# A change to a kernel

A Trainium2 kernel in raw Bass. Each change is traced through the code before it is run; then its result is given, and at the end why.

## The inputs

From the reference program:

~~~python
kernel_name = 'mk_conv_attn_hybrid_d2_conv_nchw384_r4_ec6125'
~~~

The reference program's inputs, by name, type and shape:

~~~text
x: float32 [16, 96, 16, 16]
L0_conv_weight_coord: float32 [1, 4, 2]
L0_conv_radius: float32 [1, 4, 1, 1]
L0_conv_weights: float32 [1, 96, 4]
L1_attn_w_attn: float32 [96, 288]
L1_attn_w_proj: float32 [96, 96]
L1_ffn_W1: float32 [384, 96]
L1_ffn_b1: float32 [384]
L1_ffn_W2: float32 [96, 384]
L1_ffn_b2: float32 [96]
~~~

## The kernel

This version passes the check below. Parts that the changes do not touch are left out, as marked.

~~~python
from contextlib import ExitStack
import numpy as np
import concourse.bass as bass
from concourse import mybir
F32 = mybir.dt.float32
BF16 = mybir.dt.bfloat16
ALU = mybir.AluOpType
ACT = mybir.ActivationFunctionType
AX = mybir.AxisListType
ds = bass.ds
P = 128
B, C, SIDE = 16, 96, 16
T = SIDE * SIDE
NT = T // P
HEADS = 6
HD = C // HEADS
KSIZE = 11
POINTS = 4
PAIRS = B // 2
HID = 4 * C
HC = HID // P
QGROUPS = 5
# ... lines 23 to 26 left out
W1_ROWS = HID // QGROUPS
W2_ROWS = C // QGROUPS
GN_EPS, LN_EPS, Q_EPS, QB = 1e-5, 1e-5, 1e-5, 128.0
NEG = -1e30
SLOTS = [(0, 0), (0, 1), (0, 2), (1, 0), (1, 1), (2, 0)]
KROWS = len(SLOTS) * HD
LN2_COLS = [slice(0, (QGROUPS - 1) * GB * NT), slice((QGROUPS - 1) * GB * NT, QGROUPS * GB * NT)]
RING = 4
# ... lines 35 to 59 left out
def build(nc, x, weight_coord, radius, conv_w, w_attn, w_proj, w1, b1, w2, b2, const, out):
    x_v = x.rearrange("b c h w -> c b (h w)")
    out_v = out.rearrange("b c h w -> c b (h w)")
    with ExitStack() as ctx:
        def sb(name, shape, dt=F32):
            return ctx.enter_context(nc.sbuf_tensor(name, shape, dt))
# ... lines 66 to 69 left out
        tok = sb("tok", [P, B, NT, C])
# ... lines 71 to 79 left out
        ident = sb("ident", [P, P])
# ... lines 81 to 83 left out
        ones = sb("ones", [P, P])
# ... lines 85 to 101 left out
        qr_ring = sb("qr_ring", [P, 2, N_ROPE])
        rest_ring = sb("rest_ring", [C, 2, 2, T])
        parts = sb("parts", [P, B * 3 * 2 * T], BF16)
        v_all = sb("v_all", [P, B, NT, C])
        stack = sb("stack", [P, RING, HEADS, 2, T], BF16)
        x_all = stack[0:C, :, :, :, :].rearrange("p r h s n -> p (r h s n)").bitcast(F32)[:, 0:B * T]
# ... lines 108 to 115 stand in the diff
        ot_ring = sb("ot_ring", [C, 2, T])
        ln2_st = sb("ln2_st", [P, B * NT, 6])
        ln2_mean = sb("ln2_mean", [P, B * NT])
        ln2_tmp = sb("ln2_tmp", [P, 3, B * NT])
        ln2_var = sb("ln2_var", [P, B * NT])
        ln2_rstd = sb("ln2_rstd", [P, B * NT])
        w1_in = sb("w1_in", [P, HC, C])
        w1_b = sb("w1_b", [C, HID])
        w2_in = sb("w2_in", [C, HID])
        w2_b = sb("w2_b", [P, HC, C])
        w_sum = sb("w_sum", [P, 2, QGROUPS])
        w_mean = sb("w_mean", [P, 2, QGROUPS])
        b1_s = sb("b1_s", [P, HC])
        b2_s = sb("b2_s", [C, 1])
        x2_ring = sb("x2_ring", [P, 2, GB * NT, C])
        amax1 = sb("amax1", [P, 2 * HC])
# ... lines 132 to 138 left out
        n_y1 = 2 * HC * HALF
# ... lines 140 to 145 left out
        bank = ctx.enter_context(nc.psum_tensor("bank", [P, 8, 512], F32))
# ... lines 147 to 152 left out
        s_setup = sem("s_setup")
        s_id16 = sem("s_id16")
        s_vones = sem("s_vones")
# ... lines 156 to 168 left out
        s_wsum = sem("s_wsum")
        s_wps = sem("s_wps")
        s_wmean = sem("s_wmean")
        s_wcen = sem("s_wcen")
        s_wsign = sem("s_wsign")
        s_wready = sem("s_wready")
        s_xn = sem("s_xn")
        s_xnt = sem("s_xnt")
        s_xs = sem("s_xs")
        s_cv = sem("s_cv")
        s_tok = sem("s_tok")
# ... lines 180 to 185 left out
        s_lt = sem("s_lt")
        s_qkv = sem("s_qkv")
        s_qk = sem("s_qk")
        s_vc = sem("s_vc")
# ... lines 190 to 194 left out
        s_rest = sem("s_rest")
        s_p1 = sem("s_p1")
        s_p2 = sem("s_p2")
        s_stack = [sem(f"s_stack{i}") for i in range(RING)]
        s_mrow = [sem(f"s_mrow{i}") for i in range(RING)]
        s_sq = sem("s_sq")
        s_max = sem("s_max")
        s_mt = sem("s_mt")
        s_mtc = sem("s_mtc")
# ... lines 204 to 212 left out
        s_ont = sem("s_ont")
        s_ontc = sem("s_ontc")
        s_proj = sem("s_proj")
        s_res = sem("s_res")
        s_l2st = sem("s_l2st")
# ... lines 218 to 245 left out
        def wait(eng, semaphore, count):
            if isinstance(count, int) and count <= 0:
                return
            eng.wait_ge(semaphore, count)
        def wait_apart(eng, semaphore, count):
            if not isinstance(count, int):
# ... lines 252 to 267 stand in the diff
            sp.dma_start(cst[:], const).then_inc(s_small, 16)
            sp.dma_start(x_all[:, 0:4, :], x_v[:, 0:4, :]).then_inc(s_xall[0], 16)
            sp.dma_start(x_all[:, 8:12, :], x_v[:, 8:12, :]).then_inc(s_xall[2], 16)
            for k in range(2):
                sp.dma_start(x_ring[:, k, :, :], x_v[:, 2 * k:2 * k + 2, :]).then_inc(s_xr[k], 16)
            sp.dma_start(wa[:], w_attn).then_inc(s_weights, 16)
            sp.dma_start(wp[:], w_proj).then_inc(s_weights, 16)
            def load_x(i, n0):
                wait(sp, s_cv, n0 - 1 + 2 * i)
                b = 2 * n0 + 4 * i
                sp.dma_start(x_ring[:, n0 % 2, :, :], x_v[:, ds(b, 2), :]).then_inc(s_xr[n0 % 2], 16)
            with sp.Fori(0, PAIRS // 2 - 1) as i:
                for u in range(2):
                    load_x(i, 2 + u)
            sp.wait_ge(s_xn, PAIRS)
            def stack_image(i, n0):
                b, slot = n0 + RING * i, n0 % RING
                wait_apart(sp, s_p0, b + 1)
                wait(sp, s_p1, b + 1)
                wait(sp, s_p2, b + 1)
                wait(sp, s_sk, 3 * (b - RING + 1))
                for r, (kp, qp) in enumerate(SLOTS):
                    q_part = parts[0:C, ds((b * 6 + qp) * T, T)]
# ... lines 291 to 311 stand in the diff
                             out_ring[:, g % 2, :].rearrange("c (b n) -> c b n", b=GB)).then_inc(s_store[g % 2], 16)
            sp.wait_ge(s_out, QGROUPS + 1)
            sp.dma_start(out_v[:, B - 1, :], out_ring[:, 1, 0:T]).then_inc(s_store[1], 16)
            sp.wait_ge(s_store[0], 16 * 3)
            sp.wait_ge(s_store[1], 16 * 3)
        @block.gpsimd
        def _(pool):
            nc.gpsimd.memset(ident[:], 0.0)
# ... lines 320 to 322 left out
            nc.gpsimd.affine_select(out=ident[:], in_=ident[:], compare_op=ALU.not_equal, fill=1.0, base=0,
# ... lines 324 to 326 left out
            nc.gpsimd.memset(ones[:], 1.0).then_inc(s_setup, 1)
# ... lines 328 to 330 left out
            nc.gpsimd.memset(stack[KROWS:KROWS + 1, :, :, 1, :].rearrange("o r h n -> o (r h) n"), 1.0).then_inc(s_kones, 1)
            pool.wait_ge(s_kones, 1)
            nc.gpsimd.memset(v_ring[:], 1.0).then_inc(s_vones, 1)
            def rope(i, n0, u):
# ... lines 335 to 338 left out
                nc.gpsimd.tensor_tensor(rs_tmp[:].rearrange("p (n t) -> p n t", t=2), swapped,
                                        cst[:, O_SIN:O_SIN + N_ROPE].rearrange("p (n t) -> p n t", t=2),
                                        ALU.mult).then_inc(s_rsin, 1)
# ... lines 342 to 344 left out
                nc.gpsimd.tensor_tensor(qr_ring[:, u, :].rearrange("p (k d h) -> p k d h", h=HEADS, d=HD),
                                        rc_ring[:, u, :].rearrange("p (k h d) -> p k d h", h=HEADS, d=HD),
                                        rs_tmp[:].rearrange("p (k h d) -> p k d h", h=HEADS, d=HD),
                                        ALU.add).then_inc(s_rope, 1)
            def third(i, n0, u):
                b = 2 * (n0 + 2 * i) + u
                wait(pool, s_p1, b + 1)
                nc.gpsimd.tensor_tensor(parts_v[:, ds(2 * b, 2), 2, :], rest_ring[:, u], parts_v[:, ds(2 * b, 2), 1, :],
                                        ALU.subtract).then_inc(s_p2, 1)
            def step_a(i, n0):
                if 1 <= n0 <= PAIRS:
                    wait(pool, s_lnvar, n0 + 2 * i)
                    nc.gpsimd.tensor_tensor(ln_rstd[:, (n0 - 1) % 2, :], ln_var[:, (n0 - 1) % 2, :], mhalf[:, 0:4],
                                            ALU.pow).then_inc(s_lnrstd, 1)
                if 2 <= n0 <= PAIRS + 1:
                    rope(i, n0 - 2, 0)
                if n0 >= 3:
                    third(i, n0 - 3, 1)
                if 2 <= n0 <= PAIRS + 1:
                    rope(i, n0 - 2, 1)
                    third(i, n0 - 2, 0)
            run(pool, step_a, **A)
            def step_b(i, n0):
                if n0 >= B:
                    return
                for hp in range(3):
                    wait_apart(pool, s_exp, 3 * (n0 + RING * i) + hp + 1)
# ... lines 372 to 377 stand in the diff
                pool.wait_ge(s_l2var, k + 1)
                nc.gpsimd.tensor_tensor(ln2_rstd[:, cols], ln2_var[:, cols], mhalf[:, cols],
                                        ALU.pow).then_inc(s_l2rstd, 1)
            def second_norm(g):
                pool.wait_ge(s_l2rstd, 1 if g < QGROUPS - 1 else 2)
                wait(pool, s_x2t, 2 * (g - 1))
                cols = slice(GB * NT * g, GB * NT * (g + 1))
                t_g = tok[:, GB * g:GB * (g + 1), :, :].rearrange("p b t c -> p (b t) c")
                nc.gpsimd.tensor_tensor(x2_ring[:, g % 2], t_g, ln2_mean[:, cols].unsqueeze(2).broadcast_to(
                    [P, GB * NT, C]), ALU.subtract).then_inc(s_x2m, 1)
                pool.wait_ge(s_x2m, g + 1)
                nc.gpsimd.tensor_tensor(x2_ring[:, g % 2], x2_ring[:, g % 2], ln2_rstd[:, cols].unsqueeze(
                    2).broadcast_to([P, GB * NT, C]), ALU.mult).then_inc(s_x2, 1)
# ... lines 391 to 407 left out
        def _(act):
            act.dma_start(wc_bc[:], weight_coord.rearrange("o p k -> o (p k)").broadcast_to([P, POINTS * 2])).then_inc(s_small, 16)
            act.dma_start(rad_bc[:], radius.rearrange("o p a b -> o (p a b)").broadcast_to([P, POINTS])).then_inc(s_small, 16)
            act.dma_start(cw_bc[:].rearrange("p c k -> p (c k)"),
                          conv_w.rearrange("o c k -> o (c k)").broadcast_to([P, C * POINTS])).then_inc(s_small, 16)
# ... lines 413 to 423 left out
            nc.scalar.copy(w1_b[:], bank[0:C, 5, 0:HID]).then_inc(s_wcopy, 1)
            act.wait_ge(s_wtr, 2)
            nc.scalar.copy(w2_b[:].rearrange("p k c -> p (k c)"), bank[:, 7, 0:HC * C]).then_inc(s_wcopy, 1)
            def step_a(i, n0):
                j = n0 + 2 * i
                def qkv_out(q, u):
                    b = 2 * q + u
                    wait(act, s_qkv, b + 1)
                    wait(act, s_rope, b - 1)
                    nc.scalar.copy(qk_ring[:, u, :].rearrange("p (t c) -> p t c", t=NT),
                                   bank[:, 5:7, 0:2 * C]).then_inc(s_qk, 1)
                    nc.scalar.copy(v_all[:, ds(b, 1), :, :].rearrange("p o t c -> p (o t) c"),
                                   bank[:, 5:7, 2 * C:3 * C]).then_inc(s_vc, 1)
                def first_parts(u):
                    b = 2 * (j - 2) + u
                    wait(act, s_qkt, b + 1)
                    nc.scalar.copy(parts_v[:, ds(2 * b, 2), 0, :], bank[0:C, 7, :].rearrange("c (s n) -> c s n", s=2)).then_inc(s_p0, 1)
                if 2 <= n0 <= PAIRS + 1:
                    qkv_out(j - 2, 1)
                    first_parts(0)
                if 1 <= n0 <= PAIRS:
                    wait(act, s_xlt, j)
                    wait(act, s_qkv, 2 * j - 4)
                    nc.scalar.copy(lt_ring[:, (n0 - 1) % 2, :], bank[0:C, 4, :]).then_inc(s_lt, 1)
                if n0 < PAIRS:
                    act.wait_ge(s_cv, j + 1)
                    nc.scalar.copy(tok[:, ds(2 * j, 2), :, :],
                                   bank[:, 2 + n0 % 2, 0:NT * 2 * C].rearrange("p (t b c) -> p b t c", t=NT, b=2)
                                   ).then_inc(s_tok, 1)
                if 2 <= n0 <= PAIRS + 1:
                    first_parts(1)
# ... lines 455 to 474 stand in the diff
                    act.wait_ge(s_sk, 3 * b + hp + 1)
                    wait(act, s_pv, b - 1)
                    nc.scalar.activation(pt_ring[:, s, 2 * hp:2 * hp + 2, :], bank[:, 3:5, 0:T + P], ACT.Exp,
                                         scale=float(HD) ** -0.5).then_inc(s_exp, 1)
                if n0 < B:
                    exps(0)
# ... lines 481 to 498 stand in the diff
                    act.wait_ge(s_x2t, 2 * g + half + 1)
                    wait(act, s_f1, 2 * HC * (g - 1))
                    nc.scalar.copy(x2t_ring[:, g % 2, half * HALF:(half + 1) * HALF],
                                   bank[0:C, half, 0:HALF]).then_inc(s_x2c, 1)
            def hidden(g, r):
                act.wait_ge(s_f1, 2 * HC * g + r + 1)
                wait(act, s_h, 2 * (g - 1))
                nc.scalar.activation(y1_ring[:, g % 2, r * HALF:(r + 1) * HALF], bank[:, 2 + r % 2, 0:HALF],
                                     ACT.Identity, bias=b1_s[:, r % HC:r % HC + 1]).then_inc(s_y1, 1)
            def gelu(g, half):
                act.wait_ge(s_clip1, 2 * g + half + 1)
                wait(act, s_f2, 2 * (g - 1))
                cols = slice(half * HC * HALF, (half + 1) * HC * HALF)
# ... lines 512 to 520 left out
            for n in range(C_STEPS):
                for half in range(2):
                    if n < QGROUPS:
                        for r in range(half * HC, (half + 1) * HC):
# ... lines 525 to 532 left out
        def _(dve):
# ... lines 534 to 543 left out
            nc.vector.tensor_scalar(nrinv[:, 1, :], nrinv[:, 0, :], -1.0, None, ALU.mult).then_inc(s_rinv, 1)
            dve.wait_ge(s_rinv, 1)
            dve.wait_ge(s_grid, 2)
            for p in range(POINTS):
                nc.vector.tensor_scalar(grid_t[:, p, 0:SIDE], grid_t[:, p, 0:SIDE], nrinv[:, 1, p:p + 1], None,
                                        ALU.mult)
                nc.vector.tensor_scalar(grid_t[:, p, SIDE:N_GRID], grid_t[:, p, SIDE:N_GRID],
                                        nrinv[:, 1, p:p + 1], 1.0, ALU.mult, ALU.add).then_inc(s_grid2, 1)
            for p in range(POINTS):
# ... lines 553 to 555 left out
                nc.vector.tensor_tensor(toep[:, p].rearrange("p t y x -> p (t y) x"), gx, gy,
                                        ALU.add).then_inc(s_cone, 1)
            for b in range(B):
                if b % 4 == 0:
                    dve.wait_ge(s_xall[b // 4], 16)
                nc.vector.bn_stats(gn_st[:, b, :], x_all[:, b, :]).then_inc(s_gst, 1)
# ... lines 562 to 566 left out
            nc.vector.tensor_scalar(gn_mean[:], bank[0:C, 4, 0:B], 1.0 / GN_GROUP, None, ALU.mult).then_inc(s_gdve, 1)
            dve.wait_ge(s_gdve, 1)
            nc.vector.tensor_tensor(gn_tmp[:, 0, :], gn_mv[:, :, 0], gn_mean[:], ALU.subtract).then_inc(s_gdve, 1)
            dve.wait_ge(s_gdve, 2)
            nc.vector.tensor_tensor(gn_tmp[:, 1, :], gn_tmp[:, 0, :], gn_tmp[:, 0, :], ALU.mult).then_inc(s_rinv, 1)
            dve.wait_ge(s_rinv, 2)
            nc.vector.tensor_tensor(gn_tmp[:, 0, :], gn_tmp[:, 1, :], gn_mv[:, :, 1], ALU.add).then_inc(s_gdve, 1)
            dve.wait_ge(s_gps, 2)
            nc.vector.tensor_scalar(gn_tmp[:, 2, :], bank[0:C, 4, B:2 * B], 1.0 / GN_GROUP, GN_EPS, ALU.mult,
                                    ALU.add).then_inc(s_gdve, 1)
            dve.wait_ge(s_setup, 1)
            nc.vector.tensor_copy(mask16[:], mask[:])
            nc.vector.tensor_copy(ident16[:], ident[:]).then_inc(s_id16, 1)
# ... lines 580 to 589 left out
            def weigh(i, n0):
# ... lines 591 to 597 left out
                last.then_inc(s_xs, 1)
# ... lines 599 to 602 left out
            nc.vector.tensor_reduce(w_sum[0:C, 0, :], w1_b[:, 0:QGROUPS * W1_ROWS].rearrange(
                "c (g r) -> c g r", g=QGROUPS), op=ALU.add, axis=AX.X).then_inc(s_wsum, 1)
            dve.wait_ge(s_wcopy, 2)
            nc.vector.tensor_reduce(w_sum[:, 1, :], w2_b[:, :, 0:QGROUPS * W2_ROWS].rearrange(
                "p k (g r) -> p g k r", g=QGROUPS), op=ALU.add, axis=AX.XY).then_inc(s_wsum, 1)
            def cosines(i, n0, u):
# ... lines 609 to 611 left out
                nc.vector.tensor_tensor(rc_ring[:, u, :], qk_ring[:, u, :], cst[:, O_COS:O_COS + N_ROPE],
                                        ALU.mult).then_inc(s_rcos, 1)
            def second_parts(i, n0, u):
# ... lines 615 to 617 left out
                nc.vector.tensor_tensor(rest_ring[:, u], bank[0:C, 7, :].rearrange("c (s n) -> c s n", s=2),
                                        parts_v[:, ds(2 * b, 2), 0, :], ALU.subtract).then_inc(s_rest, 1)
                dve.wait_ge(s_rest, b + 1)
                nc.vector.tensor_copy(parts_v[:, ds(2 * b, 2), 1, :], rest_ring[:, u]).then_inc(s_p1, 1)
            def step_a(i, n0):
                j = n0 + 2 * i
                if n0 + 1 < PAIRS:
                    normalise(i, n0 + 1)
                if 1 <= n0 <= PAIRS:
                    s = (n0 - 1) % 2
                    wait_apart(dve, s_tok, j)
                    for t in range(4):
                        nc.vector.bn_stats(ln_st[:, s, t, :], tok[:, ds(2 * (j - 1) + t // 2, 1), t % 2, :]
                                           .rearrange("p o c -> p (o c)")).then_inc(s_lnst, 1)
                    wait_apart(dve, s_lnst, 4 * j)
                    for t in range(4):
                        last = nc.vector.bn_aggr(ln_mv[:, s, t, :], ln_st[:, s, t, :])
                    last.then_inc(s_lnmv, 1)
                    dve.wait_ge(s_lnmv, j)
                    nc.vector.tensor_scalar(ln_var[:, s, :], ln_mv[:, s, :, 1], LN_EPS, None,
                                            ALU.add).then_inc(s_lnvar, 1)
                if 2 <= n0 <= PAIRS + 1:
                    cosines(i, n0 - 2, 0)
                if n0 >= 3:
                    second_parts(i, n0 - 3, 1)
                if 1 <= n0 <= PAIRS:
                    s = (n0 - 1) % 2
                    dve.wait_ge(s_lnrstd, j)
                    wait(dve, s_xlt, j - 2)
                    for t in range(4):
                        last = nc.vector.tensor_scalar(
                            xl_ring[:, s, t, :], tok[:, ds(2 * (j - 1) + t // 2, 1), t % 2, :].rearrange(
                                "p o c -> p (o c)"), ln_mv[:, s, t, 0:1], ln_rstd[:, s, t:t + 1],
                            ALU.subtract, ALU.mult)
                    last.then_inc(s_xl, 1)
                if 2 <= n0 <= PAIRS + 1:
                    cosines(i, n0 - 2, 1)
                if n0 + 1 < PAIRS:
                    weigh(i, n0 + 1)
# ... lines 657 to 677 stand in the diff
                if h == 0:
# ... lines 679 to 691 stand in the diff
                dve.wait_ge(s_l2st, cols.stop // NT)
                nc.vector.tensor_tensor(ln2_mean[:, cols], even, odd, ALU.add)
                nc.vector.tensor_tensor(ln2_tmp[:, 0, cols], even, odd, ALU.subtract)
                nc.vector.tensor_tensor(ln2_tmp[:, 1, cols], ln2_st[:, cols, 2], ln2_st[:, cols, 5],
                                        ALU.add).then_inc(s_l2mv, 1)
                dve.wait_ge(s_l2mv, 2 * k + 1)
                nc.vector.tensor_scalar(ln2_mean[:, cols], ln2_mean[:, cols], 0.5, None, ALU.mult)
                nc.vector.tensor_scalar(ln2_tmp[:, 1, cols], ln2_tmp[:, 1, cols], 1.0 / C, LN_EPS, ALU.mult, ALU.add)
                nc.vector.scalar_tensor_tensor(ln2_tmp[:, 2, cols], ln2_tmp[:, 0, cols], 0.25, ln2_tmp[:, 0, cols],
                                               ALU.mult, ALU.mult).then_inc(s_l2mv, 1)
                dve.wait_ge(s_l2mv, 2 * k + 2)
                nc.vector.tensor_tensor(ln2_var[:, cols], ln2_tmp[:, 1, cols], ln2_tmp[:, 2, cols],
                                        ALU.add).then_inc(s_l2var, 1)
            def step_b(i, n0):
                b = n0 + RING * i
# ... lines 707 to 737 stand in the diff
                nc.vector.tensor_scalar(gmax[:, 2:3], gmax[:, 1:2], Q_EPS, None, ALU.add).then_inc(signal[0], 1)
                dve.wait_ge(signal[0], 3 * count - 2)
                nc.vector.reciprocal(gmax[:, 3:4], gmax[:, 2:3]).then_inc(signal[0], 1)
                top = (QB - Q_EPS) / QB
                nc.vector.tensor_scalar(lim[:, 1:2], gmax[:, 2:3], top, None, ALU.mult)
                nc.vector.tensor_scalar(lim[:, 2:3], gmax[:, 2:3], -top, None, ALU.mult).then_inc(signal[0], 1)
                dve.wait_ge(signal[0], 3 * count)
                nc.vector.tensor_scalar(lim[:, 0:1], gmax[:, 3:4], QB, None, ALU.mult).then_inc(signal[1], 1)
            def largest_hidden(g, r):
                dve.wait_ge(s_y1, 2 * HC * g + r + 1)
                return nc.vector.tensor_reduce(amax1[:, r:r + 1], y1_ring[:, g % 2, r * HALF:(r + 1) * HALF],
                                               op=ALU.max, axis=AX.X, apply_absolute_value=True)
            for n in range(C_STEPS):
                if 1 <= n <= QGROUPS:
                    dve.wait_ge(s_sc1, n)
                    for half in range(2):
                        y = y1_ring[:, (n - 1) % 2, half * HC * HALF:(half + 1) * HC * HALF]
                        lim = lim1[:, (n - 1) % 2, :]
                        nc.vector.tensor_scalar(y, y, lim[:, 1:2], lim[:, 2:3], ALU.min, ALU.max).then_inc(s_clip1, 1)
                if n < QGROUPS:
                    for r in range(HC):
# ... lines 759 to 794 left out
            nc.vector.tensor_copy(out_ring[:, 1, 0:T], bank[0:C, 0, 0:T]).then_inc(s_out, 1)
        @block.tensor
        def _(pe):
# ... lines 798 to 811 left out
            def transpose_pair(i, n0):
                j, s = n0 + 2 * i, n0 % 2
                pe.wait_ge(s_xn, j + 1)
                wait(pe, s_xs, j - 1)
# ... lines 816 to 821 left out
            def convolve(i, n0, t, k):
                s = n0 % 2
                dst = bank[:, 2 + s, t * 2 * C:(t + 1) * 2 * C]
# ... lines 825 to 833 left out
            def transpose_qk(i, n0, u):
                b = 2 * (n0 + 2 * i) + u
                pe.wait_ge(s_rope, b + 1)
                wait(pe, s_rest, b)
# ... lines 838 to 842 left out
            def project_qkv(i, n0, u):
                b = 2 * (n0 + 2 * i) + u
                wait(pe, s_qk, b)
                wait(pe, s_vc, b)
# ... lines 847 to 854 left out
            def step_a(i, n0):
                j = n0 + 2 * i
                if n0 < PAIRS:
                    pe.wait_ge(s_xr[n0 % 2], 16 * (n0 // 2 + i + 1))
                    pe.wait_ge(s_xs, j + 1)
                    wait(pe, s_tok, j - 1)
                    convolve(i, n0, 0, 0)
                if n0 + 1 < PAIRS:
                    transpose_pair(i, n0 + 1)
                if 2 <= n0 <= PAIRS + 1:
                    project_qkv(i, n0 - 2, 1)
                if n0 < PAIRS:
                    convolve(i, n0, 0, 1)
                    convolve(i, n0, 1, 0)
                if 2 <= n0 <= PAIRS + 1:
                    transpose_qk(i, n0 - 2, 0)
                if 1 <= n0 <= PAIRS:
                    pe.wait_ge(s_xl, j)
                    wait(pe, s_lt, j - 1)
                    for t in range(4):
                        last = nc.tensor.transpose(bank[0:C, 4, t * P:(t + 1) * P], xl_ring[:, (n0 - 1) % 2, t, :],
                                                   ident[:])
                    last.then_inc(s_xlt, 1)
                if n0 < PAIRS:
                    convolve(i, n0, 1, 1).then_inc(s_cv, 1)
                if 2 <= n0 <= PAIRS + 1:
                    transpose_qk(i, n0 - 2, 1)
                if 1 <= n0 <= PAIRS:
# ... lines 883 to 897 stand in the diff
                    pe.wait_ge(s_stack[slot], 16 * len(SLOTS) * (n0 // RING + i + 1))
                wait(pe, s_max, HEADS * b + h - 2)
                for t in range(NT):
                    first, size = t * P, (t + 1) * P
                    nc.tensor.matmul(bank[:, h % 3, first:first + size],
                                     stack[0:KROWS, slot, h, 0, t * P:(t + 1) * P],
                                     stack[0:KROWS, slot, h, 1, 0:size], start=True, stop=False)
                    last = nc.tensor.matmul(bank[:, h % 3, first + t * P:first + size], ident16[:], mask16[:],
                                            start=False, stop=True)
                last.then_inc(s_sq, 1)
# ... lines 908 to 914 stand in the diff
                    nc.tensor.matmul(bank[:, 3 + e, P:P + T], stack[0:KROWS + 1, slot, h, 1, 0:P],
                                     stack[0:KROWS + 1, slot, h, 0, :], start=True, stop=True)
                    last = nc.tensor.matmul(bank[:, 3 + e, 0:P], stack[0:KROWS + 1, slot, h, 1, P:T],
                                            stack[0:KROWS + 1, slot, h, 0, P:T], start=True, stop=True)
                last.then_inc(s_sk, 1)
            def transpose_max(i, n0):
                b = n0 + RING * i
# ... lines 922 to 928 stand in the diff
                pe.wait_ge(s_v, b + 1)
                wait(pe, s_o, b)
                for g in range(2):
                    for t in range(NT):
                        for e in range(3):
                            h = 3 * g + e
                            rows = slice(2 * HD * e, 2 * HD * (e + 1))
                            w = v_ring[:, s, t, h, :]
                            if t == 0:
                                nc.tensor.matmul(bank[rows, 7, g * T:(g + 1) * T], w, pt_ring[:, s, h, P:P + T],
                                                 start=True, stop=False)
                            else:
                                last = nc.tensor.matmul(bank[rows, 7, g * T + P:(g + 1) * T], w,
                                                        pt_ring[:, s, h, 0:P], start=False, stop=True)
                last.then_inc(s_pv, 1)
            def transpose_o(i, n0):
                b, s = n0 + RING * i, n0 % 2
                pe.wait_ge(s_o, b + 1)
                wait(pe, s_mtc, b + 3 if n0 + 2 < B else B)
                wait(pe, s_on, b)
                for t in range(NT):
                    for g in range(2):
                        k = 2 * t + g
                        last = nc.tensor.transpose(bank[:, 5, k * C:(k + 1) * C],
                                                   o_ring[:, s, g * T + t * P:g * T + (t + 1) * P], ident[0:C, 0:C])
                last.then_inc(s_otr, 1)
            def transpose_norm(i, n0):
                b = n0 + RING * i
                pe.wait_ge(s_on, b + 1)
                wait(pe, s_res, b)
                for t in range(NT):
                    last = nc.tensor.transpose(bank[0:C, 6, t * P:(t + 1) * P], o_norm[:, t, :], ident[:])
                last.then_inc(s_ont, 1)
            def project_out(i, n0):
                b, s = n0 + RING * i, n0 % 2
                pe.wait_ge(s_ontc, b + 1)
                for t in range(NT):
# ... lines 966 to 992 stand in the diff
            pe.wait_ge(s_wready, 1)
            def transpose_x2(g):
                pe.wait_ge(s_x2, g + 1)
                for half in range(2):
                    wait(pe, s_x2c, 2 * (g - 1) + half + 1)
                    for t in range(3):
                        last = nc.tensor.transpose(bank[0:C, half, t * P:(t + 1) * P], x2_ring[:, g % 2, 3 * half + t, :],
                                                   ident[:])
                    last.then_inc(s_x2t, 1)
            def first_product(g, r):
                half, k = r // HC, r % HC
                pe.wait_ge(s_x2c, 2 * g + half + 1)
                wait(pe, s_y1, 2 * HC * g + r - 1)
                nc.tensor.matmul(bank[:, 2 + r % 2, 0:HALF], w1_b[:, k * P:(k + 1) * P],
                                 x2t_ring[:, g % 2, half * HALF:(half + 1) * HALF],
                                 start=True, stop=True).then_inc(s_f1, 1)
            def second_product(g, half):
                pe.wait_ge(s_h, 2 * g + half + 1)
                wait(pe, s_y2, 2 * (g - 1) + half + 1)
                for k in range(HC):
                    r = half * HC + k
                    last = nc.tensor.matmul(bank[0:C, 4 + half, 0:HALF], w2_b[:, k, :],
                                            h_ring[:, g % 2, r * HALF:(r + 1) * HALF],
                                            start=(k == 0), stop=(k == HC - 1))
# ... lines 1017 to 1064 left out
~~~

## The check

Each version is built for the chip and then run in the instruction-level simulator with its race detector on. The run must end, and the outputs must be finite and agree with the reference within bounds. A version can fail by a data race, a semaphore race, a deadlock, NaN or inf, wrong values, a read of memory that it has not written, or a refusal by the build. The simulator fills memory that was never written with NaN and refuses most reads of bytes that still belong to an earlier tile. The race detector takes semaphore waits and drains, with what follows from them, as order. Queue order serves between TensorE's matmuls and transposes, except in the row-tile case below; on another engine it does not order a compute instruction's write after an earlier compute instruction's read, whatever the distance. It also counts as data races, when nothing orders them, two engines on one PSUM bank and 32-partition quadrant, reads included; two matmuls from different row tiles of one tiling mode into one bank and quadrant; and two Pool instructions in which different Q7 cores both read or both write the same 16 partitions, the cores being counted from each operand's start partition. A wait on an engine's compute instruction covers its earlier compute instructions. Most reads of SBUF or PSUM bytes last written under another tensor's name are refused, padding included.

## Change 1, to the kernel above

~~~diff
--- before.py
+++ after.py
@@ -108,8 +108,8 @@
         x_all = x_all.rearrange("c (b n) -> c b n", b=B)
         v_ring = sb("v_ring", [P, 2, NT, HEADS, 2 * HD])
         pt_ring = sb("pt_ring", [P, 2, HEADS, T + P])
-        nmax = sb("nmax", [P, 2, HEADS * NT])
-        nmax_t = sb("nmax_t", [HEADS * NT, 2, P], BF16)
+        nmax = sb("nmax", [P, 2, NT, HEADS])
+        nmax_t = sb("nmax_t", [HEADS, 2, T], BF16)
         o_ring = sb("o_ring", [C, 2, 2 * T])
         rsum = sb("rsum", [P, NT * HEADS])
         o_norm = sb("o_norm", [P, NT, C])
@@ -252,16 +252,16 @@
                 eng.compute_val(count)
             eng.wait_ge(s_ident, 1)
             wait(eng, semaphore, count)
-        def run(eng, step, first, unroll, laps, last):
-            for n in range(first):
+        def run(eng, step, first, unroll, laps, last, start=0):
+            for n in range(start, first):
                 step(0, n)
             with eng.Fori(0, laps) as i:
                 for u in range(unroll):
                     step(i, first + u)
             for n in range(first + unroll * laps, last):
                 step(0, n)
-        A = dict(first=3, unroll=2, laps=2, last=PAIRS + 3)
-        BB = dict(first=2, unroll=RING, laps=3, last=B + 1)
+        A = dict(first=3, unroll=2, laps=2, last=PAIRS)
+        BB = dict(start=2, first=2, unroll=RING, laps=3, last=B + 2)
         C_STEPS = QGROUPS + 2
         @block.sync
         def _(sp):
@@ -291,21 +291,11 @@
                     src = bass.AP(q_part.tensor, q_part.offset, [q_part.ap[0], [(3 + kp - qp) * T, 2], [1, T]])
                     dst = stack[r * HD:(r + 1) * HD, slot, :, :, :].rearrange("d h s n -> d (h s n)")
                     sp.dma_start(dst, src).then_inc(s_stack[slot], 16)
-            def max_row(i, n0):
-                b, slot = n0 + RING * i, n0 % RING
-                wait(sp, s_mtc, b + 1)
-                for t in range(NT):
-                    dst = stack[KROWS:KROWS + 1, slot, :, 0, t * P:(t + 1) * P]
-                    sp.dma_start(dst, nmax_t[t * HEADS:(t + 1) * HEADS, n0 % 2, :]).then_inc(s_mrow[slot], 16)
-            for n in range(3):
+            for n in range(RING):
                 stack_image(0, n)
-            max_row(0, 0)
-            def step_b(i, n0):
-                if n0 + 1 < B:
-                    max_row(i, n0 + 1)
-                if n0 + 3 < B:
-                    stack_image(i, n0 + 3)
-            run(sp, step_b, first=1, unroll=RING, laps=3, last=B + 1)
+            with sp.Fori(0, B // RING - 1) as i:
+                for n in range(RING):
+                    stack_image(i, RING + n)
             for g in range(QGROUPS):
                 sp.wait_ge(s_out, g + 1)
                 sp.dma_start(out_v[:, g * GB:(g + 1) * GB, :],
@@ -372,6 +362,10 @@
                     v = pt_ring[:, n0 % 2, 2 * hp:2 * hp + 2, 0:2 * P]
                     nc.gpsimd.affine_select(out=v, in_=v, compare_op=ALU.is_ge, fill=0.0, base=0,
                                             pattern=[[0, 2], [0, 2], [1, P]], channel_multiplier=-1).then_inc(s_sel, 1)
+            for n in range(3):
+                step_a(0, PAIRS + n)
+                if n:
+                    step_b(0, n - 1)
             run(pool, step_b, **BB)
             def second_rstd(k):
                 cols = LN2_COLS[k]
@@ -455,20 +449,23 @@
                 if 1 <= n0 <= PAIRS:
                     qkv_out(j - 1, 0)
             run(act, step_a, **A)
-            act.wait_ge(s_wcen, 2)
-            nc.scalar.activation(w1_b[:, 0:QGROUPS * W1_ROWS], w1_b[:, 0:QGROUPS * W1_ROWS], ACT.Sign)
-            nc.scalar.activation(w2_b[:, :, 0:QGROUPS * W2_ROWS], w2_b[:, :, 0:QGROUPS * W2_ROWS],
-                                 ACT.Sign).then_inc(s_wsign, 1)
             def max_out(i, n0):
                 b = n0 + RING * i
                 wait(act, s_mt, b + 1)
                 prev = (n0 - 2) % RING
-                wait(act, s_mrow[prev], 16 * NT * ((n0 - 2) // RING + i + 1))
-                nc.scalar.copy(nmax_t[:, n0 % 2, :], bank[0:HEADS * NT, 5, 3 * P:4 * P]).then_inc(s_mtc, 1)
-            max_out(0, 0)
+                wait(act, s_mrow[prev], 16 * ((n0 - 2) // RING + i + 1))
+                nc.scalar.copy(nmax_t[:, n0 % 2, :].rearrange("h (t n) -> h t n", t=NT),
+                               bank[0:HEADS, 4:6, 3 * P:4 * P]).then_inc(s_mtc, 1)
+                act.wait_ge(s_mtc, b + 1)
+                dst = stack[KROWS:KROWS + 1, n0 % RING, :, 0, :]
+                act.dma_start(dst, nmax_t[:, n0 % 2, :]).then_inc(s_mrow[n0 % RING], 16)
             def step_b(i, n0):
                 b = n0 + RING * i
                 s = n0 % 2
+                if n0 >= 2:
+                    wait(act, s_ont, b - 1)
+                    wait(act, s_proj, b - 3)
+                    nc.scalar.copy(ot_ring[:, s, :], bank[0:C, 6, 0:T]).then_inc(s_ontc, 1)
                 if n0 + 1 < B:
                     max_out(i, n0 + 1)
                 def exps(hp):
@@ -481,18 +478,23 @@
                     nc.scalar.copy(v_ring[:, s, :, :, 0:HD].rearrange("p t h d -> p (t h) d"),
                                    v_all[:, ds(b, 1), :, :].rearrange("p o t (h d) -> p (o t h) d", d=HD)
                                    ).then_inc(s_v, 1)
-                if n0 >= 1:
+                if 1 <= n0 <= B:
                     wait(act, s_pv, b)
                     wait(act, s_otr, b - 2)
                     nc.scalar.copy(o_ring[:, 1 - s, :], bank[0:C, 7, :]).then_inc(s_o, 1)
                 if n0 < B:
                     exps(1)
                     exps(2)
-                if n0 >= 1:
-                    wait(act, s_ont, b)
-                    wait(act, s_proj, b - 2)
-                    nc.scalar.copy(ot_ring[:, 1 - s, :], bank[0:C, 6, 0:T]).then_inc(s_ontc, 1)
             act.wait_ge(s_vones, 1)
+            step_a(0, PAIRS)
+            act.wait_ge(s_wcen, 2)
+            nc.scalar.activation(w1_b[:, 0:QGROUPS * W1_ROWS], w1_b[:, 0:QGROUPS * W1_ROWS], ACT.Sign)
+            nc.scalar.activation(w2_b[:, :, 0:QGROUPS * W2_ROWS], w2_b[:, :, 0:QGROUPS * W2_ROWS],
+                                 ACT.Sign).then_inc(s_wsign, 1)
+            max_out(0, 0)
+            for n in range(2):
+                step_a(0, PAIRS + 1 + n)
+                step_b(0, n)
             run(act, step_b, **BB)
             def channel_major(g):
                 for half in range(2):
@@ -657,21 +659,6 @@
                 if 2 <= n0 <= PAIRS + 1:
                     second_parts(i, n0 - 2, 0)
             run(dve, step_a, **A)
-            dve.wait_ge(s_wps, 1)
-            nc.vector.tensor_scalar(w_mean[0:C, 0, :], bank[0:C, 7, 0:QGROUPS], 1.0 / (W1_ROWS * C), None, ALU.mult)
-            nc.vector.tensor_scalar(w_mean[:, 1, :], bank[:, 7, QGROUPS:2 * QGROUPS], 1.0 / (W2_ROWS * HID), None,
-                                    ALU.mult).then_inc(s_wmean, 1)
-            dve.wait_ge(s_wmean, 1)
-            v1 = w1_b[:, 0:QGROUPS * W1_ROWS].rearrange("c (g r) -> c g r", g=QGROUPS)
-            nc.vector.tensor_tensor(v1, v1, w_mean[0:C, 0, :].unsqueeze(2).broadcast_to([C, QGROUPS, W1_ROWS]),
-                                    ALU.subtract).then_inc(s_wcen, 1)
-            for k in range(HC):
-                v2 = w2_b[:, k, 0:QGROUPS * W2_ROWS].rearrange("p (g r) -> p g r", g=QGROUPS)
-                last = nc.vector.tensor_tensor(
-                    v2, v2, w_mean[:, 1, :].unsqueeze(2).broadcast_to([P, QGROUPS, W2_ROWS]), ALU.subtract)
-            last.then_inc(s_wcen, 1)
-            nc.vector.memset(w1_b[:, QGROUPS * W1_ROWS:HID], 0.0)
-            nc.vector.memset(w2_b[:, :, QGROUPS * W2_ROWS:C], 0.0).then_inc(s_wready, 1)
             def maxima(i, n0, h):
                 b = n0 + RING * i
                 dve.wait_ge(s_sq, HEADS * b + h + 1)
@@ -679,13 +666,10 @@
                     wait(dve, s_mt, b - 1)
                 for t in range(NT):
                     first = t * P
-                    last = nc.vector.tensor_reduce(nmax[:, n0 % 2, HEADS * t + h:HEADS * t + h + 1],
+                    last = nc.vector.tensor_reduce(nmax[:, n0 % 2, t, h:h + 1],
                                                    bank[:, h % 3, first:first + (t + 1) * P],
                                                    op=ALU.max, axis=AX.X, negate=True)
                 last.then_inc(s_max, 1)
-            for n in range(2):
-                for h in range(HEADS):
-                    maxima(0, n, h)
             def second_stats(k):
                 cols = LN2_COLS[k]
                 even, odd = ln2_st[:, cols, 1], ln2_st[:, cols, 4]
@@ -707,31 +691,60 @@
                 if n0 == B:
                     second_stats(0)
                 if n0 + 2 < B:
-                    for h in range(4):
+                    for h in range(2):
                         maxima(i, n0 + 2, h)
-                if n0 >= 1:
+                if n0 >= 2:
+                    dve.wait_ge(s_proj, b - 1)
+                    t_b = tok[:, ds(b - 2, 1), :, :].rearrange("p o t c -> p (o t) c")
+                    nc.vector.tensor_tensor(t_b, bank[:, 6, T:T + NT * C].rearrange("p (t c) -> p t c", t=NT), t_b,
+                                            ALU.add).then_inc(s_res, 1)
+                if n0 + 2 < B:
+                    for h in range(2, 4):
+                        maxima(i, n0 + 2, h)
+                if n0 >= 2:
+                    wait_apart(dve, s_res, b - 1)
+                    for t in range(NT):
+                        last = nc.vector.bn_stats(
+                            ln2_st[:, ds(2 * (b - 2) + t, 1), :].rearrange("p o k -> p (o k)"),
+                            tok[:, ds(b - 2, 1), t, :].rearrange("p o c -> p (o c)"))
+                    last.then_inc(s_l2st, 1)
+                if 1 <= n0 <= B:
                     dve.wait_ge(s_otr, b)
                     o = bank[:, 5, 0:4 * C].rearrange("p (n k) -> p n k", k=2 * HD)
                     nc.vector.reciprocal(rsum[:], o[:, :, HD]).then_inc(s_rsum, 1)
+                if n0 + 2 < B:
+                    maxima(i, n0 + 2, 4)
+                if 1 <= n0 <= B:
                     dve.wait_ge(s_rsum, b)
                     wait(dve, s_ont, b - 1)
                     nc.vector.tensor_tensor(o_norm[:].rearrange("p t (h d) -> p (t h) d", d=HD), o[:, :, 0:HD],
                                             rsum[:].unsqueeze(2).broadcast_to([P, NT * HEADS, HD]),
                                             ALU.mult).then_inc(s_on, 1)
                 if n0 + 2 < B:
-                    for h in range(4, HEADS):
-                        maxima(i, n0 + 2, h)
-                if n0 >= 1:
-                    dve.wait_ge(s_proj, b)
-                    t_b = tok[:, ds(b - 1, 1), :, :].rearrange("p o t c -> p (o t) c")
-                    nc.vector.tensor_tensor(t_b, bank[:, 6, T:T + NT * C].rearrange("p (t c) -> p t c", t=NT), t_b,
-                                            ALU.add).then_inc(s_res, 1)
-                    wait_apart(dve, s_res, b)
-                    for t in range(NT):
-                        last = nc.vector.bn_stats(
-                            ln2_st[:, ds(2 * (b - 1) + t, 1), :].rearrange("p o k -> p (o k)"),
-                            tok[:, ds(b - 1, 1), t, :].rearrange("p o c -> p (o c)"))
-                    last.then_inc(s_l2st, 1)
+                    maxima(i, n0 + 2, 5)
+            step_a(0, PAIRS)
+            for n in range(2):
+                for h in range(HEADS):
+                    maxima(0, n, h)
+            step_a(0, PAIRS + 1)
+            dve.wait_ge(s_wps, 1)
+            nc.vector.tensor_scalar(w_mean[0:C, 0, :], bank[0:C, 3, 0:QGROUPS], 1.0 / (W1_ROWS * C), None, ALU.mult)
+            nc.vector.tensor_scalar(w_mean[:, 1, :], bank[:, 3, QGROUPS:2 * QGROUPS], 1.0 / (W2_ROWS * HID), None,
+                                    ALU.mult).then_inc(s_wmean, 1)
+            dve.wait_ge(s_wmean, 1)
+            v1 = w1_b[:, 0:QGROUPS * W1_ROWS].rearrange("c (g r) -> c g r", g=QGROUPS)
+            nc.vector.tensor_tensor(v1, v1, w_mean[0:C, 0, :].unsqueeze(2).broadcast_to([C, QGROUPS, W1_ROWS]),
+                                    ALU.subtract).then_inc(s_wcen, 1)
+            for k in range(HC):
+                v2 = w2_b[:, k, 0:QGROUPS * W2_ROWS].rearrange("p (g r) -> p g r", g=QGROUPS)
+                last = nc.vector.tensor_tensor(
+                    v2, v2, w_mean[:, 1, :].unsqueeze(2).broadcast_to([P, QGROUPS, W2_ROWS]), ALU.subtract)
+            last.then_inc(s_wcen, 1)
+            nc.vector.memset(w1_b[:, QGROUPS * W1_ROWS:HID], 0.0)
+            nc.vector.memset(w2_b[:, :, QGROUPS * W2_ROWS:C], 0.0).then_inc(s_wready, 1)
+            step_b(0, 0)
+            step_a(0, PAIRS + 2)
+            step_b(0, 1)
             run(dve, step_b, **BB)
             second_stats(1)
             def bounds(gmax, lim, signal, count):
@@ -883,15 +896,6 @@
                     pe.wait_ge(s_lt, j)
                     project_qkv(i, n0 - 1, 0)
             run(pe, step_a, **A)
-            pe.wait_ge(s_rest, B)
-            pe.wait_ge(s_tok, PAIRS)
-            pe.wait_ge(s_id16, 1)
-            pe.wait_ge(s_vones, 1)
-            pe.wait_ge(s_setup, 1)
-            pe.wait_ge(s_wsum, 2)
-            nc.tensor.matmul(bank[0:C, 7, 0:QGROUPS], ones[0:C, 0:C], w_sum[0:C, 0, :], start=True, stop=True)
-            nc.tensor.matmul(bank[:, 7, QGROUPS:2 * QGROUPS], ones[:], w_sum[:, 1, :], start=True,
-                             stop=True).then_inc(s_wps, 1)
             def scores_q(i, n0, h):
                 b, slot = n0 + RING * i, n0 % RING
                 if h == 0:
@@ -908,7 +912,7 @@
             def scores_k(i, n0, hp):
                 b, slot = n0 + RING * i, n0 % RING
                 if hp == 0:
-                    pe.wait_ge(s_mrow[slot], 16 * NT * (n0 // RING + i + 1))
+                    pe.wait_ge(s_mrow[slot], 16 * (n0 // RING + i + 1))
                 wait(pe, s_exp, 3 * b + hp)
                 for e in range(2):
                     h = 2 * hp + e
@@ -922,7 +926,9 @@
                 pe.wait_ge(s_max, HEADS * (b + 1))
                 wait(pe, s_mtc, b)
                 wait(pe, s_on, b - 2)
-                nc.tensor.transpose(bank[0:HEADS * NT, 5, 3 * P:4 * P], nmax[:, n0 % 2, :], ident[:]).then_inc(s_mt, 1)
+                for t in range(NT):
+                    last = nc.tensor.transpose(bank[0:HEADS, 4 + t, 3 * P:4 * P], nmax[:, n0 % 2, t, :], ident[:])
+                last.then_inc(s_mt, 1)
             def weighted_values(i, n0):
                 b, s = n0 + RING * i, n0 % 2
                 pe.wait_ge(s_sel, 3 * (b + 1))
@@ -966,27 +972,45 @@
                     last = nc.tensor.matmul(bank[:, 6, T + t * C:T + (t + 1) * C], ot_ring[:, s, t * P:(t + 1) * P],
                                             wp[:], start=True, stop=True)
                 last.then_inc(s_proj, 1)
-            for n in range(2):
-                for h in range(HEADS):
-                    scores_q(0, n, h)
-            transpose_max(0, 0)
-            pe.wait_ge(s_wmean, 1)
             def step_b(i, n0):
                 if n0 + 1 < B:
                     transpose_max(i, n0 + 1)
                 for hp in range(3):
                     if n0 < B:
                         scores_k(i, n0, hp)
+                    if n0 >= 2 and hp == 0:
+                        project_out(i, n0 - 2)
                     if n0 + 2 < B:
                         for h in (2 * hp, 2 * hp + 1):
                             scores_q(i, n0 + 2, h)
-                    if n0 >= 1 and hp == 0:
+                    if 1 <= n0 <= B and hp == 0:
                         weighted_values(i, n0 - 1)
-                    if n0 >= 1 and hp == 1:
+                    if 1 <= n0 <= B and hp == 1:
                         transpose_o(i, n0 - 1)
-                if n0 >= 1:
+                if 1 <= n0 <= B:
                     transpose_norm(i, n0 - 1)
-                    project_out(i, n0 - 1)
+            step_a(0, PAIRS)
+            pe.wait_ge(s_xs, PAIRS)
+            pe.wait_ge(s_tok, PAIRS)
+            pe.wait_ge(s_id16, 1)
+            pe.wait_ge(s_vones, 1)
+            pe.wait_ge(s_setup, 1)
+            pe.wait_ge(s_wsum, 2)
+            nc.tensor.matmul(bank[0:C, 3, 0:QGROUPS], ones[0:C, 0:C], w_sum[0:C, 0, :], start=True, stop=True)
+            nc.tensor.matmul(bank[:, 3, QGROUPS:2 * QGROUPS], ones[:], w_sum[:, 1, :], start=True,
+                             stop=True).then_inc(s_wps, 1)
+            for n in range(2):
+                for h in range(HEADS):
+                    scores_q(0, n, h)
+            pe.wait_ge(s_lt, PAIRS)
+            transpose_max(0, 0)
+            step_a(0, PAIRS + 1)
+            pe.wait_ge(s_wmean, 1)
+            step_b(0, 0)
+            step_a(0, PAIRS + 2)
+            pe.wait_ge(s_vc, B)
+            pe.wait_ge(s_rest, B)
+            step_b(0, 1)
             run(pe, step_b, **BB)
             pe.wait_ge(s_res, B)
             pe.wait_ge(s_wsign, 1)
~~~

### Trace

1. Hunks in order.
   - Shapes: `nmax` becomes [P, 2, NT, HEADS], and `nmax_t` becomes [HEADS, 2, T].
   - `run` gains `start`. A ends at PAIRS=8. BB starts at 2 and ends at B+2.
   - SP: `max_row` goes. Images 0..3 are loaded first, then a loop loads 4..15.
   - Pool: step_a(8..10) interleaves with step_b(0), step_b(1).
   - ACT: `max_out` reads banks 4 and 5 and issues the row DMA (s_mrow). The Sign pair sits between step_a(8) and step_a(9). The ot copy lags by two.
   - DVE: weight centring (s_wmean, s_wcen, s_wready) moves after step_a(9). The residual lags by two.
   - PE: weight sums move to bank 3, the max goes to banks 4 and 5, and step_a(8..10) interleaves with step_b(0..1).

2. Loop counts. A runs 0..2, then 2 laps of 2 (3..6), then 7, so step_a(8), (9), (10) stay explicit with i=0. For BB, `range(2, 2)` is empty, the laps cover 2..13, and the tail runs 14..17. step_b(0) and (1) are explicit. Every index appears once on each of the four engines.

3. SP. `stack_image` for b=4 waits for s_sk 3·(4-4+1)=3, which is scores_k of image 0 finished. PE's scores_q of image 0 come earlier on PE, so slot 0's readers are finished. b=15 waits for 36, which is image 11. s_mrow is now 16 per image: image 0 waits for 16 and image 4 for 32 on slot 0. The one DMA per image from `max_out` matches.

4. `max_out` operands. The transpose of `nmax[:, s, t, :]` ([128, 6]) goes to 6 partitions by 128 columns. The copy reads `bank[0:HEADS, 4:6, 3 * P:4 * P]` as [6, 2, 128] into bf16 SBUF as "h t n". The DMA destination is one partition by HEADS by T, 1536 elements, and the source is 6×256, also 1536. Before the DMA, `act.wait_ge(s_mtc, b + 1)` orders the copy. The sizes agree.

5. Weight sums in bank 3. The last convolution there is pair 7, whose reader is ACT's `tok` copy; `pe.wait_ge(s_tok, PAIRS)` covers it. scores_k, which writes banks 3 and 4, comes after `pe.wait_ge(s_wmean, 1)`, so DVE's read of bank 3 is finished by then. Banks 0..2 for scores_q come after s_xs 8 and s_tok 8. What else uses banks 0 and 1 in lines 580 to 597 is not printed.

6. Bank 5 around `transpose_max(0, 0)`. It writes bank 5, partitions 0..5. PE's waits ahead of it include s_wsum 2, s_max 6 and s_lt 8. ACT's step_a(8) does the lt copy (s_lt 8), then `first_parts(1)`, then `qkv_out(7, 0)`, b=14, which reads `bank[:, 5:7, ...]`. Does a PE wait cover that read? s_lt 8 comes before it on ACT. s_max 6 comes from DVE after its step_a(8), whose cosines are (6,0) and (6,1), images 12 and 13, so image 14's copy need not be finished. PE waits for s_vc 15 only in the next `project_qkv`, b=15. No printed wait orders the two accesses, so two engines can meet in bank 5, quadrant 0.

7. The same bank later. `project_qkv(0, 7, 1)` waits for s_qk 15 and s_vc 15, both from image 14's copies, then writes banks 5 and 6. `max_out(0, 0)` on ACT reads bank 5 after those increments, and no s_mtc wait is printed there (lines 847 to 854 are left out). This is a second possible conflict, if ACT gets that far.

8. Does ACT get that far? Its queue after the loop is step_a(8), then `act.wait_ge(s_wcen, 2)`, two Sign activations, `max_out(0, 0)`, and then step_a(9). The only s_wcen increments are DVE's two centring steps, after DVE's `step_a(0, PAIRS + 1)`.

9. DVE's step_a(9), j=9:
   - `cosines(0, 7, 0)` has b=14, supplied by ACT's step_a(8).
   - `second_parts(0, 6, 1)` has b=13, supplied by ACT's step_a(8), `first_parts(1)`.
   - `cosines(0, 7, 1)` has b=15 and reads `qk_ring[:, 1, :]`. Its writer for b=15 is `qkv_out(j - 2, 1)` at ACT n0=9: q=7, u=1.
   - `second_parts(0, 7, 0)` has b=14 and reads `parts_v[:, ds(28, 2), 0, :]`. Its writer is `first_parts(0)` at ACT n0=9: b=2·7+0=14.

   So DVE needs two results of ACT's step_a(9) before it can reach the centring.

10. The first waits inside those two functions are in lines 609 to 611 and 615 to 617, left out. Without a wait for s_qk 16, the cosines of image 15 would be a cross-engine read unordered with its write. s_p0 15 for `second_parts` stands the same way. With those waits, the ring is: ACT stops at s_wcen 2 before step_a(9); DVE stops in step_a(9) for s_qk 16; s_qk 16 is issued only in ACT's step_a(9).

11. Can another increment open the ring? s_qk has one increment, in `qkv_out`; 0..14 are issued by ACT's step_a(8), giving 15. s_wcen has two, both on DVE behind the stop. PE cannot help: it reaches `pe.wait_ge(s_wmean, 1)`, which also lies behind DVE. Before the change all of step_a came ahead of the Sign wait on ACT and ahead of the centring on DVE, so the ring is new.

12. What runs before the stop. DVE passes step_a(8) and both images' maxima, PE issues `transpose_max(0, 0)` and `project_qkv` for b=15, and `transpose_qk` for b=14. ACT never reaches step 7's read, so that conflict does not execute; step 6's does, and is correctly called unordered rather than certain to overlap.

13. Remaining places. The residual lag: step_b(n) takes b-2 with s_proj b-1, and `project_out(n0-2)` is issued before it in PE's step_b(n), so the counts agree. `n0=B+1=17` finishes image 15. Pool's step_b returns for n0 ≥ B.

14. Weighing. The ring of steps 8 to 11 stops every schedule: ACT waits on DVE's centring while DVE waits on ACT's step_a(9). The bank 5 conflict of step 6 is a real second fault, and could be reported first by a detector that stops at once; the Trainium skill does not say how that would rank. The forecast is a deadlock, with a data race as the nearest alternative.

Verdict before the run: it deadlocks (chance of passing: 3 in 100).

### Result

The version failed with a data race.

~~~text
PsumBankConflict: PSUM bank conflict (core 0): PE WRITE(bank) and the earlier Activation READ(bank) both use PSUM bank 5, partitions 0-31, and nothing orders them: the earlier instruction is Activation instruction #75 and engine PE is only synchronized with Activation instructions through #72.
Prior Instruction I-955 : ACT TensorCopy out=[dt.float32@v_all_set+2688:[[3072, 128], [1, 192]]] in=[dt.float32@bank_set+2752:[[4096, 128], [512, 2], [1, 96]]]  update:S[s_vc]++1
Current Instruction I-3088 :  PE Matmult out=[dt.float32@bank_set+2944:[[4096, 6], [1, 128]]] in=[dt.float32@ident_set:[[128, 128], [1, 128]], dt.float32@nmax_set+6:[[24, 128], [1, 6]]] start_tensor_calc=True stop_tensor_calc=True is_transpose=True tile_size=(128, 32) tile_position=(0, 0)  update:S[s_mt]++1
~~~

## Trying a fix

Step 6 found it: Activation #75 is image 14's `v_all` copy; PE, synchronized through #72, writes bank 5 from `nmax_set+6`. Steps 7 to 11 need cures too. In bank 4, `transpose_max` lacks a wait for `exps`, and `scores_k` one for `max_out`.

~~~diff
--- before.py
+++ after.py
@@ -488,12 +488,12 @@
             act.wait_ge(s_vones, 1)
             step_a(0, PAIRS)
+            max_out(0, 0)
+            for n in range(2):
+                step_a(0, PAIRS + 1 + n)
+                step_b(0, n)
             act.wait_ge(s_wcen, 2)
             nc.scalar.activation(w1_b[:, 0:QGROUPS * W1_ROWS], w1_b[:, 0:QGROUPS * W1_ROWS], ACT.Sign)
             nc.scalar.activation(w2_b[:, :, 0:QGROUPS * W2_ROWS], w2_b[:, :, 0:QGROUPS * W2_ROWS],
                                  ACT.Sign).then_inc(s_wsign, 1)
-            max_out(0, 0)
-            for n in range(2):
-                step_a(0, PAIRS + 1 + n)
-                step_b(0, n)
             run(act, step_b, **BB)
             def channel_major(g):
@@ -914,4 +914,5 @@
                 if hp == 0:
                     pe.wait_ge(s_mrow[slot], 16 * (n0 // RING + i + 1))
+                    wait(pe, s_mtc, b + 2 if n0 + 1 < B else B)
                 wait(pe, s_exp, 3 * b + hp)
                 for e in range(2):
@@ -927,4 +928,5 @@
                 wait(pe, s_mtc, b)
                 wait(pe, s_on, b - 2)
+                wait(pe, s_exp, 3 * (b - 1))
                 for t in range(NT):
                     last = nc.tensor.transpose(bank[0:HEADS, 4 + t, 3 * P:4 * P], nmax[:, n0 % 2, t, :], ident[:])
@@ -1003,6 +1005,7 @@
                 for h in range(HEADS):
                     scores_q(0, n, h)
-            pe.wait_ge(s_lt, PAIRS)
+            pe.wait_ge(s_vc, B - 1)
             transpose_max(0, 0)
+            pe.wait_ge(s_mtc, 1)
             step_a(0, PAIRS + 1)
             pe.wait_ge(s_wmean, 1)
~~~

s_vc 15 covers image 14's copies, and s_mtc 1 puts `max_out(0, 0)` before `project_qkv` of image 15. With Sign after `step_b(0, 1)`, ACT's step_a(9) no longer waits for DVE's centring. In bank 4, s_exp 3·(b-1) and s_mtc b+2 order both directions; their producers need nothing later from PE. The main risk is another unordered pair hidden behind these, or a left-out wait that differs from the likely one. Chance of passing: 80 in 100.

The patched version stopped with an error in the simulator.

~~~text
ValueError: sem-ge-reg wait on semaphore #178 (s_proj) compares with register Activation_tmp_1006 = -1, which the hardware reads as unsigned 4294967295. A wait value must be between 0 and 2147483647.
~~~

### A second try, on top of the first

The first fault is gone: the run passed the prologue, and another fault that it hid now shows. The message names the change's line `wait(act, s_proj, b - 3)`. `run(act, step_b, **BB)` enters its loop at n0=2, i=0, so the count is 2-3=-1. There b holds the loop variable, so it is not an int, and the skip in `wait` for counts of 0 or less does not apply. The repair needs a count of at least 0 that still protects `ot_ring`, last read by `project_out` of image b-4. Count b-2 is 0 at entry and also covers image b-3, whose product PE issues in step_b(b-1) before the `transpose_norm` that s_ont b-1 already awaits. The other printed loop counts reach no negative: s_otr b-2 is 0, s_on is 1, and SP's s_sk is 3.

~~~diff
--- before.py
+++ after.py
@@ -465,5 +465,5 @@
                 if n0 >= 2:
                     wait(act, s_ont, b - 1)
-                    wait(act, s_proj, b - 3)
+                    wait(act, s_proj, b - 2)
                     nc.scalar.copy(ot_ring[:, s, :], bank[0:C, 6, 0:T]).then_inc(s_ontc, 1)
                 if n0 + 1 < B:
~~~

At n0=2 the register now holds 0, and at n0=17 the count is 15. The stronger wait adds no ring, because s_ont b-1 already implies it, and the next s_proj increment needs the ot copy that follows this wait. The risk left is an unordered pair in the steady loop, which has not yet run; the bank walk through banks 3 to 7 finds each printed pair ordered. Chance of passing: 85 in 100.

The patched version passed the check.

The pass confirms that the first pair, the ring and the negative count are gone; no chip ran it. The patch cures them. The waits added for bank 4 were not tested alone; they give up the overlaps of `transpose_max` with the last `exps` and of `scores_k` with `max_out`. "each printed pair ordered" leans on left-out waits in at least one place: `transpose_max(0, 1)` writes bank 5 before `pe.wait_ge(s_vc, B)`, and image 15's `v_all` copy is ordered before it through `s_wmean` and the left-out waits of `second_parts`. That `s_vc` wait could move ahead of the transpose.

## Why change 1 failed

The check's rule decides: two engines on one PSUM bank and quadrant need an order, whatever their columns. In the kernel before the change, `pe.wait_ge(s_rest, B)` stood ahead of the transpose and likely gave it.

The second run adds a rule: a count in a register is read as unsigned, and `wait` skips only ints. Before the change ACT waited for `s_proj` at b - 2, which is 0 when the loop starts at n0=2.

A chip is exposed to the first fault too: the Trainium skill's PSUM page says such an overlap raises `PSUM_COLLISION` and spoils reads. Whether the two would overlap in time is not run.

The trace in hindsight. Step 6 found the exact pair; step 14 ranked it wrongly. "stops every schedule" was set above a conflict that, by step 12, PE issues before the ring stops it. The check asks for a missing order, not an overlap, so being "unordered rather than certain to overlap" was no reason to demote it.

The ring of steps 8 to 11 follows from the printed order and likely left-out waits, but no run reached it. Step 11 is likely wrong about PE: PE does not reach `pe.wait_ge(s_wmean, 1)`, because `transpose_qk(0, 7, 1)` in its step_a(9) first waits for `s_rope` 16, which stands behind DVE's cosines of image 15. The ring is the same either way. The patched version lacks it: `act.wait_ge(s_wcen, 2)` now follows `step_b(0, 1)`. Step 7's conflict is also gone there, through `pe.wait_ge(s_mtc, 1)`.

Step 4 checked only the shapes of `bank[0:HEADS, 4:6, 3 * P:4 * P]`. Bank 4 is also read by `exps` through `bank[:, 3:5, 0:T + P]` and written by `scores_k`. At PE's step_b(2), `transpose_max` of image 3 had no wait that covers image 1's third `s_exp`, and in step_b(0) `scores_k` had none for image 1's `max_out`. One step earlier, `pe.wait_ge(s_rest, B)` does not cover image 0's third `s_exp` either. None of these was run without its added wait.

Steps 2 and 13 checked the loop's indices and the residual's counts on DVE and PE, but not ACT's b - 3 at the loop's first n0, which is -1.

To carry over. When a PSUM write moves ahead of a phase's tail, list every other engine's last access, read or write, to that bank and quadrant and require an order that covers it, by a wait or by a chain of waits; under this check, if both accesses are issued before the stop, report such a missing order ahead of a deadlock that lies later on the same queue. Also evaluate every changed wait count at the loop's first index.
